# Transformer block: layer norm, rotary causal attention, projection, low-rank GELU MLP

A Trainium2 kernel in raw Bass, and a series of changes to it. Each change is traced through the code, then its result is given.

The kernel runs eight blocks of 1024 rows by 256 columns through normalisation, rotary causal attention in 32 groups of 12 slots, an output projection with normalisation and residual, and a low-rank GELU stage. In Python, `order_of_work` simulates the engines: it keeps a deque for each pair of engine and step name, takes the links between steps from `needs` (PE steps also need free banks), and gives each engine the step that can start earliest, with ties broken by due time. The engine functions then emit one fixed in-order list per engine. PE writes eight PSUM banks, ACT and DVE empty them, POOL does powers, rotations and residuals, and SP moves data. At run time only the written semaphore waits order the engines, so a wait is met only if the plan puts the raising step where it can be reached.

## The inputs

The reference program's inputs, by name, type and shape:

~~~text
L0_attn_x: float32 [8, 1024, 256]
L0_attn_qkv_w: float32 [768, 256]
L0_attn_qkv_b: float32 [768]
L0_attn_proj_w: float32 [256, 256]
L0_attn_proj_b: float32 [256]
L0_ffn_U1: float32 [256, 64]
L0_ffn_V1: float32 [64, 1024]
L0_ffn_b1: float32 [1024]
L0_ffn_U2: float32 [1024, 64]
L0_ffn_V2: float32 [64, 256]
L0_ffn_b2: float32 [256]
~~~

## The kernel

This version passes the check below. Parts that the changes do not touch are left out, as marked.

~~~python
import collections
import numpy as np
import concourse.bass as bass
from concourse import mybir
from contextlib import ExitStack
class Waits:
    def __init__(self, engine):
        self.engine, self.known = engine, {}
    def wait_ge(self, sem, value):
        if value > self.known.get(id(sem), 0):
            self.known[id(sem)] = value
            self.engine.wait_ge(sem, value)
NB, NT, D, FF, RK = 8, 1024, 256, 1024, 64
NG = 4 * NB
SLOTS, LAG, LEAD, LOAD = 12, 3, 15, 21
PER = 4 * SLOTS
TERMS_Q, TERMS_K = (0, 0, 1), (0, 1, 0)
WIDTHS = [(0, 0), (0, 1), (0, 2), (0, 3)] + [(1, j) for j in range(8)]
MAXES = [(2, 0), (6, 1), (3, 0), (1, 0), (4, 0), (5, 0), (6, 0), (5, 1), (7, 0), (7, 1), (0, 0), (4, 1)]
FIRST = [(t, 0) for t in range(4)] + [m for m in MAXES if m[0] >= 4]
ROWS, SHIFT = 48, 50
def width(s):
    c, j = WIDTHS[s]
    off = max(0, 128 * (j - 4 * c))
    return c, j, off, 512 - off
def reach(g, s):
    t, half = (MAXES if g else FIRST)[s]
    return t, half, 512 * half, 512 if (t >= 4 and half == 0) else 128 * (t % 4 + 1)
def diagonal(s):
    c, j = WIDTHS[s]
    return j >= 4 * c
def open_end(g, s):
    t, half, _, _ = reach(g, s)
    return t < 4 or half == 1
def units(n):
    return [(0, 1)] if n <= 256 else [(0,), (1,)]
UNITS = sum(len(units(width(s)[3])) for s in range(SLOTS))
STEPS = {(358, 1), (373, 0)} | {(374 + n // 2, 2 * (n % 2)) for n in range(13)} | {
# ... lines 39 to 66 left out
def post_times(b, c):
    z = PER * b + (46 if c == 0 else 52)
    at = [(z + k, ("att", b, c, k)) for k in range(2)] + [(z + 3 - c, ("proj", b, c, 0)), (z + 4, ("proj", b, c, 2))]
    at += [(z + 5 + j / 2, ("y_stats", b, c, j)) for j in range(4)]
    at += [(z + 6.5, (n, b, c)) for n in ("y_dev", "y_pow", "y_shift")]
    at += [(z + 8 + j / 2, ("y_rows", b, c, j)) for j in range(4)]
    return at + [(z + 10.5 + j / 2, ("residual", b, c, j)) for j in (0, 2)] + [(z + 11.5, ("store", b, c))]
TAKEN = ("xt", "qk", "values", "fold", "chain_turn", "ot", "att", "proj")
def due_times():
    at = [(20.5, ("fold",))]
    for b in range(NB):
        at += [(PER * (b - 1) - 20 + t if b else t, step) for t, step in prep_times(b)]
        at += post_times(b, 0) + post_times(b, 1)
        if b >= 2:
            at.append((PER * (b - 1) - 24, ("load_x", b)))
    for g in range(NG):
        if g:
            at.append((SLOTS * g - LOAD, ("load_group", g, None)))
        for s in range(SLOTS):
            t = SLOTS * g + s
            for u in range(len(units(reach(g, s)[3]))):
                at += [(t - LEAD + u / 2, (n, g, s, u)) for n in ("max", "max_out")]
            pairs = units(width(s)[3])
            for u in range(len(pairs)):
                at += [(t + u / 2, (n, g, s, u)) for n in ("score", "exp")]
            if diagonal(s):
                at.append((t + 1, ("select", g, s)))
            at.append((t + LAG + 0.25, ("product", g, s)))
            c, j = WIDTHS[s]
            if j == 4 * c + 3:
                at += [(t + LAG + 0.5, ("ot_copy", g, c)), (t + LAG + 1.5, ("ot", g, c))]
        z = SLOTS * (g + 1) - LEAD
        at += [(z, ("chain_a", g)), (z, ("chain_b", g)), (z + 0.5, ("chain_turn", g)), (z + 0.5, ("shift", g))]
    at += [(t, (step[0] + "_out",) + step[1:]) for t, step in at if step[0] in TAKEN]
    return sorted(at, key=lambda a: a[0])
# ... lines 102 to 112 left out
    def front_a(n):
        return [("f_stats", n), ("f_rows", n)] if n < 2 * NB else []
    def front_b(n):
        return [("f_turn", n, 0), ("f_turn", n, 1), ("f_u1", n)] if n < 2 * NB else []
    def back(i):
        js = (0, 1, 2, 3)
        return [("f_y", i, j) for j in js] + [("f_spread", i, js), ("f_norm", i, js, 0), ("f_norm", i, js, 1)]
# ... lines 120 to 138 left out
def forward_times():
    more = {"f_load": ("f_load", "f_zero", "f_fill"), "f_stats": ("f_stats", "f_pow"), "f_turn": ("f_turn", "f_turn_out"),
            "f_u1": ("f_u1", "f_u1_out"), "up": ("up", "gelu"), "f_y": ("f_y", "f_y_out"),
            "f_spread": ("f_spread", "f_ypow", "f_shift"), "f_norm": ("f_norm", "f_res", "f_store")}
    early = sorted(t + h / 4 for t, h in STEPS)
    at = []
    for n, steps in enumerate(forward_steps()):
        t = early[n] if n < len(early) else 400 + n / 4
        for what, *of in steps:
            at += [(t, (name, *of)) for name in more.get(what, (what,))]
            if what == "down" and of[1] == 7:
                at.append((t, ("q_out", of[0])))
            if what == "f_norm" and of[2] == 1 and of[0] + 5 < NB:
                at.append((t, ("f_next", of[0] + 5)))
    return at
def needs(step):
    what, *at = step
    if what == "load_x":
        return [("residual", at[0] - 3, 1, 2)]
    if what in ("ln_stats", "ln_dev", "ln_pow", "ln_shift", "ln_rows"):
        b, c = at[:2]
        last = (b, 0) if c else (b - 1, 1)
        return {"ln_stats": [("load_x", b), ("ln_dev", *last)], "ln_dev": [("ln_stats", b, c, 3), ("ln_shift", *last)],
                "ln_pow": [("ln_dev", b, c), ("ln_rows", *last, 3)], "ln_shift": [("ln_pow", b, c), ("ln_rows", *last, 3)],
                "ln_rows": [("ln_shift", b, c), ("xt", *last, 1)]}[what]
    if what == "xt":
        return [("ln_rows", *at[:2], 3)]
    if what == "xt_out":
        return [("xt", *at), ("values", at[0] - 1, 6)]
# ... lines 168 to 234 left out
    if what == "proj":
        return [("att_out", *at[:2], 1)]
    if what == "proj_out":
        return [("proj", *at), ("store", at[0] - 1, at[1]), ("fold_out",)]
    if what in ("y_stats", "y_dev", "y_pow", "y_shift", "y_rows", "residual", "store"):
        b, c = at[:2]
        return {"y_stats": [("proj_out", b, c, 2), ("y_dev", b - 1, 1)], "y_dev": [("y_stats", b, c, 3), ("y_shift", b - 1, 1)],
                "y_pow": [("y_dev", b, c), ("y_rows", b - 1, c, 3)], "y_shift": [("y_pow", b, c), ("y_rows", b - 1, c, 3)],
                "y_rows": [("y_shift", b, c)], "residual": [("y_rows", b, c, 3)], "store": [("residual", b, c, 2)]}[what]
    if what in ("fold_out",):
        return [("fold", *at)]
    return forward_needs(what, at)
def forward_needs(what, at):
# ... lines 248 to 254 left out
    if what == "f_rest":
        return [("product", NG - 1, SLOTS - 1)]
    if what == "f_next":
        return [("f_res", at[0] - 5, (0, 1, 2, 3), a) for a in range(2)] + [("store", at[0], c) for c in range(2)]
    if what == "f_stats":
        i = at[0] // 2
        return [("f_rows", at[0] - 1), ("f_fill",) if i < 3 else ("f_rest",) if i < 5 else ("f_next", i)]
    if what == "f_pow":
        return [("f_stats", *at)]
    if what == "f_rows":
        return [("f_pow", *at), ("f_turn", at[0] - 4, 1), ("f_weights",)]
    if what == "f_turn":
        n, k = at
        return [("f_rows", n), ("f_turn_out", n - 1 + k, 1 - k)]
    if what == "f_turn_out":
# ... lines 270 to 274 left out
        return [("f_u1", n)] + ([("up", (n - 4) // 2, n % 2, 7)] if n >= 4 else [])
    if what == "up":
        i, a, f = at
        n = 16 * i + 2 * f + a - 3
        return [("f_u1_out", 2 * i + a), ("exp", NG - 1, SLOTS - 1, 0), ("gelu", n // 16, n % 2, n % 16 // 2)]
    if what == "gelu":
        return [("up", *at), ("down", at[0] - 2, 7)]
    if what == "down":
        i, f = at
        return [("gelu", i, 1, f), ("q_out", i - 1)]
    if what == "q_out":
        return [("down", at[0], 7), ("f_y", at[0] - 2, 3)]
    if what == "f_y":
# ... lines 288 to 306 left out
TAKER = {}
# ... lines 308 to 315 left out
def rope_by(b, c, p):
    return "DVE" if b == 0 and c == p else "POOL"
def round_by(b, c, p):
    return "ACT" if b == 0 and c != p else "DVE"
def taker(step):
    what, *at = step
    if what in ("rope", "rest"):
        return rope_by(*at[:3])
    if what == "round":
        return round_by(*at)
    if what in ("f_norm", "f_res"):
        last = at[0] == NB - 1 and at[2] == 0
        return {"f_norm": ("DVE", "ACT"), "f_res": ("POOL", "DVE")}[what][last]
    return TAKER[what]
EMPTIES = {"max_out": "max", "exp": "score", **{name + "_out": name for name in TAKEN}}
FILLS = {source: name for name, source in EMPTIES.items()}
COST = {"xt": 440, "qk": 1730, "values": 1730, "fold": 870, "chain_turn": 110, "ot": 440, "att": 440, "proj": 1730,
# ... lines 333 to 337 left out
        "f_stats": 2500, "f_rows": 1900, "f_u1_out": 1450, "f_y_out": 1550, "f_spread": 1400, "f_shift": 170,
        "ln_pow": 1100, "select": 640, "y_pow": 1100, "residual": 1300, "f_pow": 1100, "f_ypow": 1600,
        "rope": 2400, "round": 750, "rest": 2360, "f_norm": 2600, "f_res": 2400,
        "load_x": 600, "send": 3300, "load_group": 5600, "shift": 2500, "store": 500, "f_load": 5000, "f_fill": 3000,
        "f_rest": 2400, "f_next": 1200, "f_store": 600}
LATE = {"PE": 270, "ACT": 160, "DVE": 60, "POOL": 60, "SP": 2500}
SWITCH = 100
def cost(step):
    what, *at = step
    if what in ("score", "max", "exp", "max_out"):
        n = width(at[1])[3] if what in ("score", "exp") else reach(*at[:2])[3]
        pairs = len(units(n)[at[2]])
        if what == "exp":
            return 80 + 830 * 2 * pairs * n // 1000
        if what == "max_out":
            return 150 + 1050 * 2 * pairs * n // 1000
        masked = what == "max" and open_end(*at[:2])
        return pairs * (10 * n // 24 + 15 + 85 * masked)
    if what == "product":
        return 40 * width(at[1])[3] // 24 + 25
    return COST[what]
def tiling(step):
    return {"score": "rows", "max": "rows", "product": "columns", "down": "columns"}.get(step[0], "whole")
def order_of_work():
    due, queues = {}, {}
    for t, step in due_times() + forward_times():
        due[step] = t
        queues.setdefault((taker(step), step[0]), collections.deque()).append(step)
    of = {}
# ... lines 367 to 376 left out
    def ready(step):
        t = known.get(step)
        if t is None:
            t = 0
            filled = FILLS.get(step[0])
            for need in needs(step) + (needs((filled,) + step[1:]) if filled else []):
                if need in due and need != step:
                    if need not in done:
                        return None
                    t = max(t, done[need])
            known[step] = t
        return t
# ... lines 389 to 406 left out
    while left:
        best = None
        for engine, heads in of.items():
            found = []
            for q in heads:
                if q:
                    t = ready(q[0])
                    if t is not None:
                        banks, there = ((), 0)
                        if engine == "PE":
                            got = room(q[0])
                            if got is None:
                                continue
                            banks, there = got
                        found.append((max(t, there, free[engine]), due[q[0]], q, banks))
            if found:
                start = min(f[0] for f in found)
                pick = min((f for f in found if f[0] <= start), key=lambda f: (f[1], f[0]))
                if best is None or pick[0] < best[0][0]:
                    best = pick, engine
        assert best is not None, "the plan stands still"
        (start, _, q, banks), engine = best
        step = q.popleft()
        took = cost(step)
        if engine == "PE":
            if tiling(step) != mode or start > free["PE"]:
                took += SWITCH
            mode = tiling(step)
            for i in banks:
                open_at[i] = None
            if banks:
                bank[step], after[step] = banks, list(dict.fromkeys(had[i] for i in banks if i in had))
                had.update(dict.fromkeys(banks, step))
        free[engine] = start + took
# ... lines 441 to 448 left out
def block_kernel(nc, x, w_qkv, b_qk, b_v, w_proj, b_proj, u1, v1, b1, u2, v2, b2,
                 tab_cos, tab_sin, tri, eye, out):
    fp32, bf16, fp32r = mybir.dt.float32, mybir.dt.bfloat16, mybir.dt.float32r
    ALU, ACT, AX = mybir.AluOpType, mybir.ActivationFunctionType, mybir.AxisListType
    EPS = 1e-5
    split = nc.dram_tensor("split_parts", (2, 2, 2, 16, 16, NT), fp32, kind="Internal").ap()
    mid = nc.dram_tensor("block_mid", (NB * NT, D), fp32, kind="Internal").ap()
# ... lines 456 to 458 left out
    ORDER, BANK, AFTER = order_of_work()
    NTH = {}
# ... lines 461 to 469 left out
    with ExitStack() as ctx:
        def sem(name):
            return ctx.enter_context(nc.semaphore(name))
        with ExitStack() as mem:
            def sb(name, shape, dt=fp32):
                return mem.enter_context(nc.sbuf_tensor(name, shape, dt))
            XH = sb("XH", [128, 4, D])
            XT = sb("XT", [128, 2, NT])
            EO = sb("EO", [128, 4, 512])
            TA = sb("TA", [128, 2, 512])
            TB = sb("TB", [128, 2, 512])
            PARTS = sb("PARTS", [128, 4, 512], fp32r)
            WQ = sb("WQ", [128, 2, 768])
            COS = sb("COS", [128, NT])
            SIN = sb("SIN", [128, NT])
            X = [sb("X0", [128, 8, D]), None, sb("X2", [128, 8, D])]
            QK = [None] * 3
            for i in (2, 0, 1):
                QK[i] = sb(f"QK{i}", [128, 2, 2, NT], fp32r)
            PB = [sb(f"PB{i}", [128, 4, 512]) for i in range(4)]
            V = [sb(f"V{i}", [128, 8, 16, 17]) for i in range(2)]
            BQ = sb("BQ", [128, 4])
            BQS = sb("BQS", [128, 4])
            BV = sb("BV", [128, 2])
            BVW = sb("BVW", [128, 2, 128])
            MASKQ = sb("MASKQ", [128, 2, 128], bf16)
            MASKK = sb("MASKK", [128, 2, 64], bf16)
            ST = sb("ST", [128, 4, 6])
            MV = sb("MV", [128, 4, 2])
            VE = sb("VE", [128, 4])
            RS = sb("RS", [128, 4])
            NM = sb("NM", [128, 4])
            M = [sb(f"M{i}", [128, 2, 2, 8]) for i in range(2)]
            MB = [sb(f"MB{i}", [128, 2, 2, 4]) for i in range(2)]
            NS = [sb(f"NS{i}", [128, 64], fp32r) for i in range(2)]
            NSROW = [sb(f"NSROW{i}", [64, 128]) for i in range(2)]
            X[1] = sb("X1", [128, 8, D])
            OT = sb("OT", [128, 512])
            AT = sb("AT", [128, 8, D])
            ATT = sb("ATT", [128, 2, 512])
            YS = [sb(f"Y{i}", [128, 4, D]) for i in range(2)]
            WP = sb("WP", [128, 2, D])
            BP = sb("BP", [128, D])
            IDF = sb("IDF", [128, 128])
            HALF = sb("HALF", [128, 4])
            ROW = sb("ROW", [1, 128])
            YST = [sb(f"YST{i}", [128, 4, 6]) for i in range(2)]
            YMV = [sb(f"YMV{i}", [128, 4, 2]) for i in range(2)]
            YVE = [sb(f"YVE{i}", [128, 4]) for i in range(2)]
            YRS = [sb(f"YRS{i}", [128, 4]) for i in range(2)]
            YNM = [sb(f"YNM{i}", [128, 4]) for i in range(2)]
            RC = sb("RC", [128, 4, 4])
        def sb(name, shape, dt=fp32):
            return ctx.enter_context(nc.sbuf_tensor(name, shape, dt))
        FP = [sb(f"F_P{i}", [128, 512], fp32r) for i in range(4)]
# ... lines 525 to 531 left out
        FIDF = sb("F_IDF", [128, 128])
        FHALF = sb("F_HALF", [128, 8])
        FST = sb("F_ST", [128, 4, 6])
        FMV = sb("F_MV", [128, 4, 2])
        FVE = sb("F_VE", [128, 4])
        FRS = sb("F_RS", [128, 4])
        FNM = sb("F_NM", [128, 4])
        FXT = sb("F_XT", [128, 2, 512])
        FXH = [sb(f"F_XH{i}", [128, 4, D]) for i in range(4)]
        V1S = FXH[3][:, :, :].rearrange("p a d -> p (a d)")
        X1 = [sb(f"F_X{i}", [128, 2, 4, D]) for i in range(3)]
        H = [sb("F_H0", [128, 2, 8, 512])]
        YF = [[sb(f"F_Y{n}{i}", [128, 8] + w) for n, w in (("ST", [6]), ("MV", [2]), ("VE", []), ("RS", []), ("NM", []))]
# ... lines 545 to 547 left out
        FQ = [sb(f"F_Q{i}", [128, 512]) for i in range(2)]
        FY = [sb(f"F_Y{i}", [128, 2, 4, D]) for i in range(2)]
        RING = ctx.enter_context(nc.psum_tensor("RING", [128, 6, 512], fp32))
        PV = ctx.enter_context(nc.psum_tensor("PV", [128, 512], fp32))
        MI = ctx.enter_context(nc.psum_tensor("MI", [128, 512], fp32))
        BANKS = [MI[:, :]] + [RING[:, i, :] for i in range(6)]
        TP, PP, QP = (RING[:, i, :] for i in (4, 5, 3))
        GP, YP = [RING[:, i, :] for i in range(3)], [PV, MI]
# ... lines 556 to 584 left out
        def x_there(b, c):
            return (s_x0, 16) if (b, c) == (0, 0) else (s_x[b % 3], 16 * (b // 3 + 1))
        def out_of(step):
            if step[0] == "max":
                return v_max, NTH[("max_out",) + step[1:]]
            if step[0] == "score":
                return a_exp, NTH[("exp",) + step[1:]]
            return o_mi[step[0]], NTH[(step[0] + "_out",) + step[1:]]
        def loaded(g):
            return s_ld[g % 3], 192 * (g // 3 + 1)
        def rotation(b, c, p):
            ta, tb = TA[:, :, :], TB[:, :, :]
            if rope_by(b, c, p) == "DVE":
                ta, tb = (Y[:, :, :].rearrange("p a d -> p (a d)").rearrange("p (a t) -> p a t", a=2) for Y in YS)
            return ta, tb
        def table(tab, c):
            return tab[:, 512 * c:512 * c + 512].unsqueeze(1).to_broadcast([128, 2, 512])
        def pair(p):
            return EO[:, 2 * p:2 * p + 2, :]
        def rounded(p):
            return PARTS[:, 2 * p:2 * p + 2, :]
        def ring(step, pairs, n):
            first = BANK[step][0] - 1
            return RING[:, first:first + 2, 0:len(pairs) * n].rearrange("p h (k n) -> p h k n", n=n)
        SCORED = [sum(len(units(width(i)[3])) for i in range(s + 1)) for s in range(SLOTS)]
        SELECTS = [sum(diagonal(i) for i in range(s + 1)) for s in range(SLOTS)]
# ... lines 611 to 625 left out
        def rest_of(e, w, b, c, p):
            w.wait_ge(c_hi[round_by(b, c, p)], NTH["round", b, c, p])
            e.tensor_tensor(pair(p), pair(p), rounded(p).bitcast(fp32), ALU.subtract).then_inc(r_l[rope_by(b, c, p)], 1)
        def round_waits(w, b, c, p):
            w.wait_ge(r_r[rope_by(b, c, p)], NTH["rope", b, c, p, 2] // 3)
            w.wait_ge(s_out[p], 64 * (SENT[b, c, p] - 1))
        def mid_done(i):
            return 16 * (i + 1)
        def sync(e):
# ... lines 635 to 656 left out
            def load_f(i):
                for c in range(2):
                    w.wait_ge(s_mid[c], mid_done(i))
                for a in range(2):
                    e.dma_start(X1[i % 5][:, a, :, :], mid_rows[2 * i + a]).then_inc(f_x[i % 5], 16)
            for step in ORDER["SP"]:
# ... lines 663 to 729 left out
                elif what == "f_rest":
                    w.wait_ge(p_pv, SLOTS * NG)
                    load_f(3)
                    load_f(4)
# ... lines 734 to 737 left out
                elif what == "f_store":
                    i, js, a = at
                    w.wait_ge(f_resv if i == NB - 1 and a == 0 else f_res, NTH["f_res", i, js, a])
                    rows = slice(js[0], js[-1] + 1)
                    e.dma_start(out_rows[2 * i + a][:, rows, :], FY[i % 2][:, a, rows, :]).then_inc(f_o[i % 2], 16)
            w.wait_ge(s_mid[0], 16 * NB)
            w.wait_ge(s_mid[1], 16 * NB)
            for k in range(2):
                w.wait_ge(f_o[k], 16 * sum(s[0] == "f_store" and s[1] % 2 == k for s in ORDER["SP"]))
        def tensor(e):
            w = Waits(e)
            w.wait_ge(s_wt, 32)
            def free(step):
                for before in AFTER[step]:
                    w.wait_ge(*out_of(before))
            def bank_of(step):
                free(step)
                return BANKS[BANK[step][0]]
            for step in ORDER["PE"]:
# ... lines 757 to 764 left out
                elif what == "qk":
                    b, c, m = at
                    w.wait_ge(o_mi["xt"], NTH["xt_out", b, c, 1])
                    w.wait_ge(s_wq, 16)
                    bank = bank_of(step)
                    for k in range(2):
                        ins = e.matmul(bank[:, :], WQ[:, k, 128 * m:128 * m + 128], XT[:, k, 512 * c:512 * c + 512],
                                       start=(k == 0), stop=(k == 1))
                    ins.then_inc(p_mi["qk"], 1)
                elif what == "values":
                    b, j0 = at
                    w.wait_ge(o_mi["xt"], NTH["xt_out", b, 1, 1])
                    m = bank_of(step)
                    for j in (j0, j0 + 1):
                        for k in range(2):
                            ins = e.matmul(m[:, 256 * (j - j0):256 * (j - j0) + 256], XT[:, k, 128 * j:128 * j + 128],
                                           WQ[:, k, 512:768], start=(k == 0), stop=(k == 1))
                    ins.then_inc(p_mi["values"], 1)
                elif what == "fold":
                    w.wait_ge(v_bvw, 1)
                    w.wait_ge(s_wp, 48)
                    m = bank_of(step)
                    for k in range(2):
                        ins = e.matmul(m[:, 0:D], BVW[:, k, :], WP[:, k, :], start=(k == 0), stop=(k == 1))
                    ins.then_inc(p_mi["fold"], 1)
                elif what == "max":
                    g, s, u = at
                    t, half, k0, n = reach(g, s)
                    if g == 0:
                        w.wait_ge(s_ld0, 192)
# ... lines 795 to 831 left out
                elif what == "product":
# ... lines 833 to 836 left out
                    if diagonal(s):
                        w.wait_ge(g_sel, 8 * g + SELECTS[s])
                    w.wait_ge(o_mi["values"], 4 * (b + 1))
                    w.wait_ge(v_pv0, 1)
                    w.wait_ge(a_ot, 2 * g + c)
                    for h in range(4):
                        ins = e.matmul(PV[32 * h:32 * h + 17, off:512], V[b % 2][:, j, 4 * (g % 4) + h, :],
                                       PB[(SLOTS * g + s) % 4][:, h, 0:n], start=(j == 0), stop=(j == 4 * c + 3))
                    ins.then_inc(p_pv, 1)
                elif what == "ot":
                    g, c = at
# ... lines 848 to 859 left out
                elif what == "proj":
                    b, c, q0 = at
                    w.wait_ge(o_mi["att"], NTH["att_out", b, c, 1])
                    m = bank_of(step)
                    for q in (q0, q0 + 1):
                        for k in range(2):
                            ins = e.matmul(m[:, 256 * (q - q0):256 * (q - q0) + 256], ATT[:, k, 128 * q:128 * q + 128],
                                           WP[:, k, :], start=(k == 0), stop=(k == 1))
                    ins.then_inc(p_mi["proj"], 1)
                elif what == "f_turn":
                    n, k = at
                    w.wait_ge(f_w, 160)
                    w.wait_ge(f_xh, n + 1)
                    if (n, k) == (0, 0):
# ... lines 874 to 885 left out
                elif what == "up":
                    i, a, f = at
                    w.wait_ge(f_v1s, 2)
                    w.wait_ge(f_lo, 2 * i + a + 1)
                    w.wait_ge(a_exp, UNITS * NG)
                    w.wait_ge(f_g, NTH[step] - 3)
                    m, p = GP[(NTH[step] - 1) % 3], FP[(2 * i + a) % 4]
# ... lines 893 to 903 left out
                elif what == "f_y":
                    i, j = at
                    w.wait_ge(f_q, i + 1)
                    w.wait_ge(a_ot, 2 * NG)
                    w.wait_ge(o_mi["proj"], 4 * NB)
                    w.wait_ge(f_y, NTH[step] - 2)
                    e.matmul(YP[j % 2][:, :], FQ[i % 2][:, 128 * j:128 * j + 128], V2[:, :],
                             start=True, stop=True).then_inc(f_v2, 1)
        def vector(e):
# ... lines 913 to 921 left out
            e.tensor_copy(BQS[:, 2:4], BQ[:, 2:4]).then_inc(v_cst, 1)
            for step in ORDER["DVE"]:
                what, *at = step
                if what == "ln_stats":
                    b, c, j = at
                    w.wait_ge(*x_there(b, c))
                    w.wait_ge(v_ag, NTH["ln_dev", b, c] - 1)
                    e.bn_stats(ST[:, j, :], X[b % 3][:, 4 * c + j, :]).then_inc(v_st, 1)
                elif what == "ln_dev":
                    b, c = at
                    w.wait_ge(v_st, NTH["ln_stats", b, c, 3])
                    w.wait_ge(g_rs, NTH["ln_dev", b, c] - 1)
                    w.wait_ge(v_nm, NTH["ln_dev", b, c] - 1)
                    for j in range(4):
                        ins = e.bn_aggr(MV[:, j, :], ST[:, j, :])
                    ins.then_inc(v_ag, 1)
                    w.wait_ge(v_ag, NTH["ln_dev", b, c])
                    e.tensor_scalar(VE[:, :], MV[:, :, 1], EPS, None, ALU.add).then_inc(v_ve, 1)
                elif what == "ln_shift":
                    b, c = at
                    w.wait_ge(g_rs, NTH["ln_dev", b, c])
                    w.wait_ge(a_xh, NTH["ln_rows", b, c, 0] - 1)
                    e.scalar_tensor_tensor(out=NM[:, :], in0=MV[:, :, 0], scalar=-1.0, in1=RS[:, :],
                                           op0=ALU.mult, op1=ALU.mult).then_inc(v_nm, 1)
                elif what == "rope":
                    rotate(e, w, *at)
# ... lines 948 to 953 left out
                elif what == "fold_weights":
# ... lines 955 to 958 left out
                    w.wait_ge(s_wp, 48)
                    e.tensor_copy(BVW[:, :, :], BV[:, :].unsqueeze(2).to_broadcast([128, 2, 128])).then_inc(v_bvw, 1)
                elif what == "fold_out":
                    w.wait_ge(p_mi["fold"], 1)
                    e.tensor_tensor(BP[:, :], MI[:, 0:D], BP[:, :], ALU.add).then_inc(o_mi["fold"], 1)
                elif what == "max_out":
                    g, s, u = at
                    t, half, k0, n = reach(g, s)
                    pairs = units(n)[u]
                    acc = (MB[g % 2][:, :, pairs[0]:pairs[-1] + 1, t - 4] if half else
                           M[g % 2][:, :, pairs[0]:pairs[-1] + 1, t])
                    w.wait_ge(p_max, NTH["max", g, s, u])
                    if g >= 2:
                        w.wait_ge(v_chain, 3 * (g - 1))
                    e.tensor_reduce(acc, ring(("max", g, s, u), pairs, n), AX.X, ALU.max).then_inc(v_max, 1)
                elif what == "chain_a":
                    g, = at
                    m = M[g % 2]
                    w.wait_ge(v_max, UNITS * (g + 1))
                    if g >= 2:
                        w.wait_ge(p_mi["chain_turn"], g - 1)
                    e.tensor_tensor(m[:, :, :, 4:8], m[:, :, :, 4:8], MB[g % 2][:, :, :, :], ALU.max).then_inc(v_chain, 1)
                    w.wait_ge(v_chain, 3 * g + 1)
                    e.tensor_scalar(NS[g % 2][:, 0:32], m[:, :, :, :].rearrange("p h k t -> p (h k t)"), -1.0, None,
# ... lines 983 to 1003 left out
                elif what == "proj_out":
                    b, c, q0 = at
                    w.wait_ge(p_mi["proj"], NTH["proj", b, c, q0])
                    w.wait_ge(o_mi["fold"], 1)
                    w.wait_ge(s_mid[c], 16 * b)
                    e.tensor_tensor(YS[c][:, q0, :], MI[:, 0:256], BP[:, :], ALU.add)
                    e.tensor_tensor(YS[c][:, q0 + 1, :], MI[:, 256:512], BP[:, :], ALU.add).then_inc(o_mi["proj"], 1)
                elif what == "y_stats":
                    b, c, j = at
                    w.wait_ge(o_mi["proj"], NTH["proj_out", b, c, 2])
                    w.wait_ge(v_yag, 2 * b)
                    e.bn_stats(YST[c][:, j, :], YS[c][:, j, :]).then_inc(v_yst, 1)
                elif what == "y_dev":
                    b, c = at
                    w.wait_ge(v_yst, NTH["y_stats", b, c, 3])
                    w.wait_ge(g_yrs, 2 * b)
                    w.wait_ge(v_ynm, 2 * b)
                    for j in range(4):
                        ins = e.bn_aggr(YMV[c][:, j, :], YST[c][:, j, :])
                    ins.then_inc(v_yag, 1)
                    w.wait_ge(v_yag, NTH["y_dev", b, c])
                    e.tensor_scalar(YVE[c][:, :], YMV[c][:, :, 1], EPS, None, ALU.add).then_inc(v_yve, 1)
                elif what == "y_shift":
                    b, c = at
                    w.wait_ge(g_yrs, NTH["y_dev", b, c])
                    if b:
                        w.wait_ge(a_yn, NTH["y_rows", b - 1, c, 3])
                    e.scalar_tensor_tensor(out=YNM[c][:, :], in0=YMV[c][:, :, 0], scalar=-1.0, in1=YRS[c][:, :],
                                           op0=ALU.mult, op1=ALU.mult).then_inc(v_ynm, 1)
                elif what == "f_zero":
                    w.wait_ge(o_mi["qk"], 8 * NB)
                    w.wait_ge(r_l["POOL"], max(NTH["rest", NB - 1, c, p] for c in range(2) for p in range(2)))
                    w.wait_ge(s_out[0], 64 * 2 * NB)
                    w.wait_ge(s_out[1], 64 * 2 * NB)
# ... lines 1038 to 1042 left out
                    w.wait_ge(f_v1s, 1)
                    e.tensor_tensor(V1B[:, :], V1S[:, :], V1A[:, :].bitcast(fp32), ALU.subtract).then_inc(f_v1s, 1)
                elif what == "f_stats":
                    n, = at
                    i, a = divmod(n, 2)
                    w.wait_ge(f_x[i % 5], 32 * (i // 5 + 1))
                    w.wait_ge(f_nm, n)
                    for j in range(4):
                        ins = e.bn_stats(FST[:, j, :], X1[i % 5][:, a, j, :])
                    ins.then_inc(f_st, 1)
                    w.wait_ge(f_st, n + 1)
                    for j in range(4):
                        ins = e.bn_aggr(FMV[:, j, :], FST[:, j, :])
# ... lines 1056 to 1058 left out
                elif what == "f_rows":
# ... lines 1060 to 1062 left out
                    e.scalar_tensor_tensor(out=FNM[:, :], in0=FMV[:, :, 0], scalar=-1.0, in1=FRS[:, :],
                                           op0=ALU.mult, op1=ALU.mult).then_inc(f_nm, 1)
                    w.wait_ge(f_nm, n + 1)
                    w.wait_ge(f_t, 2 * (n - 3))
                    w.wait_ge(f_v1s, 2)
# ... lines 1068 to 1071 left out
                elif what == "f_u1_out":
# ... lines 1073 to 1075 left out
                    if n >= 4:
                        w.wait_ge(f_v1, NTH["up", (n - 4) // 2, n % 2, 7])
                    e.tensor_copy(p[:, :], PP[:, :]).then_inc(f_hi, 1)
                    w.wait_ge(f_hi, n + 1)
                    e.tensor_tensor(p[64:128, :], PP[64:128, :], p[64:128, :].bitcast(fp32), ALU.subtract).then_inc(f_lo, 1)
                elif what == "f_y_out":
                    i, j = at
                    y = FY[i % 2]
                    w.wait_ge(p_pv, SLOTS * NG)
                    w.wait_ge(f_v2, NTH["f_y", i, j])
                    if i >= 2:
# ... lines 1087 to 1092 left out
                elif what == "f_spread":
                    i, js = at
                    YS_, YM, YV, _, _ = YF[i % 2]
# ... lines 1096 to 1105 left out
                elif what == "f_shift":
                    i, js = at
                    _, YM, _, YR, YN = YF[i % 2]
# ... lines 1109 to 1115 left out
                elif what == "f_norm":
                    i, js, a = at
                    y = FY[i % 2]
                    _, _, _, YR, YN = YF[i % 2]
# ... lines 1120 to 1130 left out
        def scalar(e):
            w = Waits(e)
            w.wait_ge(v_cst, 1)
            for step in ORDER["ACT"]:
# ... lines 1135 to 1141 left out
                elif what == "xt_out":
                    b, c, k = at
                    w.wait_ge(p_mi["xt"], NTH["xt", b, c, k])
                    w.wait_ge(p_mi["values"], 4 * b)
                    e.activation(XT[:, k, 512 * c:512 * c + 512], BANKS[BANK["xt", b, c, k][0]][:, :], ACT.Copy).then_inc(o_mi["xt"], 1)
                elif what == "qk_out":
                    b, c, m = at
                    w.wait_ge(p_mi["qk"], NTH["qk", b, c, m])
                    w.wait_ge(s_out[m // 2], 64 * (SENT[b, c, m // 2] - 1))
                    e.activation(EO[:, m, :], BANKS[BANK["qk", b, c, m][0]][:, :], ACT.Identity, bias=BQS[:, m:m + 1],
                                 scale=0.25 if m < 2 else 1.0).then_inc(o_mi["qk"], 1)
                elif what == "round":
                    b, c, p = at
                    round_waits(w, b, c, p)
                    e.activation(rounded(p), pair(p), ACT.Copy).then_inc(c_hi["ACT"], 1)
                elif what == "values_out":
                    b, j0 = at
                    w.wait_ge(p_mi["values"], NTH["values", b, j0])
                    if b >= 2:
                        w.wait_ge(p_pv, PER * (b - 1))
                    e.activation(V[b % 2][:, j0:j0 + 2, :, 0:16],
                                 BANKS[BANK["values", b, j0][0]][:, :].rearrange("p (j h d) -> p j h d", j=2, h=16),
                                 ACT.Copy).then_inc(o_mi["values"], 1)
                elif what == "chain_turn_out":
                    g, = at
# ... lines 1167 to 1170 left out
                elif what == "exp":
# ... lines 1172 to 1174 left out
                    buf = PB[(SLOTS * g + s) % 4][:, :, 0:n].rearrange("p (k h) n -> p h k n", h=2)
                    w.wait_ge(p_score, NTH["score", g, s, u])
                    w.wait_ge(p_pv, SLOTS * g + s - 3)
                    e.activation(buf[:, :, pairs[0]:pairs[-1] + 1, :], ring(("score", g, s, u), pairs, n), ACT.Exp).then_inc(a_exp, 1)
                elif what == "ot_copy":
                    g, c = at
                    w.wait_ge(p_pv, SLOTS * g + (4 if c == 0 else 12))
                    w.wait_ge(p_mi["ot"], 2 * g + c)
                    e.activation(OT[:, :], PV[:, :], ACT.Copy).then_inc(a_ot, 1)
                elif what == "att_out":
                    b, c, k = at
                    w.wait_ge(p_mi["att"], NTH["att", b, c, k])
                    w.wait_ge(p_mi["proj"], 2 * (2 * b + c))
                    e.activation(ATT[:, k, :], MI[:, :], ACT.Copy).then_inc(o_mi["att"], 1)
                elif what == "y_rows":
                    b, c, j = at
                    w.wait_ge(v_ynm, NTH["y_dev", b, c])
                    e.activation(YS[c][:, j, :], YS[c][:, j, :], ACT.Identity,
                                 scale=YRS[c][:, j:j + 1], bias=YNM[c][:, j:j + 1]).then_inc(a_yn, 1)
                elif what == "f_turn_out":
                    n, k = at
                    w.wait_ge(f_t, 2 * n + k + 1)
                    w.wait_ge(f_u1, n)
                    e.activation(FXT[:, k, :], TP[:, :], ACT.Copy).then_inc(f_xt, 1)
                elif what == "gelu":
                    i, a, f = at
                    w.wait_ge(p_pv, SLOTS * NG)
                    w.wait_ge(f_w, 160)
                    w.wait_ge(f_v1, NTH["up", i, a, f])
                    w.wait_ge(f_u2, i - 1)
                    e.activation(H[i % 2][:, a, f, :], GP[(NTH["up", i, a, f] - 1) % 3][:, :], ACT.Gelu_apprx_tanh,
                                 bias=B1[:, f:f + 1]).then_inc(f_g, 1)
                elif what == "q_out":
# ... lines 1208 to 1220 left out
        def gpsimd(e):
# ... lines 1222 to 1227 left out
            for step in ORDER["POOL"]:
                what, *at = step
                if what == "ln_pow":
                    b, c = at
                    w.wait_ge(v_ve, NTH["ln_dev", b, c])
                    w.wait_ge(a_xh, 4 * (NTH["ln_dev", b, c] - 1))
                    e.tensor_tensor(RS[:, :], VE[:, :], HALF[:, :], ALU.pow).then_inc(g_rs, 1)
                elif what == "rope":
# ... lines 1236 to 1244 left out
                elif what == "y_pow":
                    b, c = at
                    w.wait_ge(v_yve, NTH["y_dev", b, c])
                    if b:
                        w.wait_ge(a_yn, NTH["y_rows", b - 1, c, 3])
                    e.tensor_tensor(YRS[c][:, :], YVE[c][:, :], HALF[:, :], ALU.pow).then_inc(g_yrs, 1)
                elif what == "residual":
                    b, c, j0 = at
# ... lines 1253 to 1261 left out
                elif what == "f_ypow":
                    i, js = at
                    rows = slice(js[0], js[-1] + 1)
                    _, _, YV, YR, _ = YF[i % 2]
# ... lines 1266 to 1281 left out
def kernel(**inputs):
# ... lines 1283 to 1286 left out
    H, HD, N = 16, 16, 1024
    def pairs(w):
        return [w.reshape(H, HD // 2, 2, -1)[:, :, p].reshape(128, -1) for p in range(2)]
# ... lines 1290 to 1296 left out
    given = {
# ... lines 1298 to 1309 left out
        "tab_cos": np.tile(np.cos(angle).T.astype(np.float32), (H, 1)),
        "tab_sin": np.tile(np.sin(angle).T.astype(np.float32), (H, 1)),
# ... lines 1312 to 1315 left out
    for name, v in given.items():
        v = np.ascontiguousarray(v)
        arrays[name] = v
        args.append(nc.dram_tensor(name, v.shape, mybir.dt.from_np(v.dtype), kind="ExternalInput").ap())
    out = nc.dram_tensor("out", (8, 1024, 256), mybir.dt.float32, kind="ExternalOutput").ap()
# ... lines 1321 to 1324 left out
~~~

## The check

Each version is built for the chip and then run in the instruction-level simulator with its race detector on. The run must end, and the outputs must be finite and agree with the reference within bounds. A version can fail by a data race (a PSUM bank conflict among them), a semaphore race, a deadlock, NaN or inf, wrong values, a read of memory that it has not written, or a refusal by the build. The simulator fills memory that was never written with NaN and refuses most reads of bytes that still belong to an earlier tile.

## Change 1, to the kernel above

This one passes the check and is taken as given; a later change starts from it.

~~~diff
--- before.py
+++ after.py
@@ -1016,8 +1016,7 @@
                 elif what == "y_dev":
                     b, c = at
                     w.wait_ge(v_yst, NTH["y_stats", b, c, 3])
-                    w.wait_ge(g_yrs, 2 * b)
-                    w.wait_ge(v_ynm, 2 * b)
+                    w.wait_ge(g_yrs, NTH["y_dev", b, c] - 1)
                     for j in range(4):
                         ins = e.bn_aggr(YMV[c][:, j, :], YST[c][:, j, :])
                     ins.then_inc(v_yag, 1)
@@ -1046,7 +1045,6 @@
                     n, = at
                     i, a = divmod(n, 2)
                     w.wait_ge(f_x[i % 5], 32 * (i // 5 + 1))
-                    w.wait_ge(f_nm, n)
                     for j in range(4):
                         ins = e.bn_stats(FST[:, j, :], X1[i % 5][:, a, j, :])
                     ins.then_inc(f_st, 1)
~~~

## Change 2, to the kernel above

~~~diff
--- before.py
+++ after.py
@@ -1011,7 +1011,6 @@
                 elif what == "y_stats":
                     b, c, j = at
                     w.wait_ge(o_mi["proj"], NTH["proj_out", b, c, 2])
-                    w.wait_ge(v_yag, 2 * b)
                     e.bn_stats(YST[c][:, j, :], YS[c][:, j, :]).then_inc(v_yst, 1)
                 elif what == "y_dev":
                     b, c = at
~~~

y_stats no longer waits for v_yag at 2 * b before bn_stats writes YST. Two things are to be checked: whether the DVE order places the previous block's y_dev for the same c ahead of each y_stats that rewrites YST[c], and whether y_dev's own wait on v_yag already makes its bn_aggr reads of YST complete before that rewrite.

The planner still holds `"y_stats": [("proj_out", b, c, 2), ("y_dev", b - 1, 1)]`. The `y_dev` steps share one DVE deque, and `post_times` gives them due times 48b + 52.5 for c = 0 and 48b + 58.5 for c = 1, so they stand as (0,0), (0,1), (1,0) and on. `y_dev(b-1,1)` is number 2b, and `y_dev(b-1,0)`, number 2b - 1, stands before it. Both are therefore ahead of every `y_stats(b,c,j)` on DVE, and for each c the previous reader of `YST[c]` comes first.

After its four `bn_aggr`, each `y_dev` has `w.wait_ge(v_yag, NTH["y_dev", b, c])` in front of the `tensor_scalar` that writes `YVE[c]`. `v_yag` rises once per `y_dev`, on the last `bn_aggr`. In `y_dev(b-1,1)` this wait asks for 2b, the same semaphore and the same count as the dropped line.

Every `bn_stats` of block b is issued on DVE behind that wait, so whatever the dropped wait ordered is ordered already, and `Waits` had emitted nothing for it. For b = 0 the dropped value was 0 and asked for nothing. `YST[c]` is rewritten only after it has been read.

Verdict: it passes the check.

Result: the version passed the check.

## Change 3, to the kernel above

This one passes the check and is taken as given; a later change starts from it.

~~~diff
--- before.py
+++ after.py
@@ -278,7 +278,7 @@
         n = 16 * i + 2 * f + a - 3
         return [("f_u1_out", 2 * i + a), ("exp", NG - 1, SLOTS - 1, 0), ("gelu", n // 16, n % 2, n % 16 // 2)]
     if what == "gelu":
-        return [("up", *at), ("down", at[0] - 2, 7)]
+        return [("up", *at), ("down", at[0] - 2, 7)] + ([("product", NG - 1, SLOTS - 1)] if at[0] else [])
     if what == "down":
         i, f = at
         return [("gelu", i, 1, f), ("q_out", i - 1)]
@@ -341,7 +341,7 @@
         "load_x": 600, "send": 3300, "load_group": 5600, "shift": 2500, "store": 500, "f_load": 5000, "f_fill": 3000,
         "f_rest": 2400, "f_next": 1200, "f_store": 600}
 LATE = {"PE": 270, "ACT": 160, "DVE": 60, "POOL": 60, "SP": 2500}
-SWITCH = 100
+SWITCH, LOAD_ROWS, STAY, SLACK = 200, 100, 1.5, 0
 def cost(step):
     what, *at = step
     if what in ("score", "max", "exp", "max_out"):
@@ -352,12 +352,13 @@
         if what == "max_out":
             return 150 + 1050 * 2 * pairs * n // 1000
         masked = what == "max" and open_end(*at[:2])
-        return pairs * (10 * n // 24 + 15 + 85 * masked)
+        return pairs * (10 * n // 24 + 15 + 170 * masked)
     if what == "product":
         return 40 * width(at[1])[3] // 24 + 25
     return COST[what]
 def tiling(step):
-    return {"score": "rows", "max": "rows", "product": "columns", "down": "columns"}.get(step[0], "whole")
+    return {"score": "rows", "max": "rows", "product": "columns", "down": "columns"}.get(
+        step[0], "columns" if step[0] in ("qk", "values", "fold", "proj") else "whole")
 def order_of_work():
     due, queues = {}, {}
     for t, step in due_times() + forward_times():
@@ -418,10 +419,13 @@
                             if got is None:
                                 continue
                             banks, there = got
-                        found.append((max(t, there, free[engine]), due[q[0]], q, banks))
+                        t, press = max(t, there, free[engine]), due[q[0]]
+                        if engine == "PE" and tiling(q[0]) == mode:
+                            press -= STAY
+                        found.append((t, press, q, banks))
             if found:
                 start = min(f[0] for f in found)
-                pick = min((f for f in found if f[0] <= start), key=lambda f: (f[1], f[0]))
+                pick = min((f for f in found if f[0] <= start + (SLACK if engine == "PE" else 0)), key=lambda f: (f[1], f[0]))
                 if best is None or pick[0] < best[0][0]:
                     best = pick, engine
         assert best is not None, "the plan stands still"
@@ -429,8 +433,10 @@
         step = q.popleft()
         took = cost(step)
         if engine == "PE":
-            if tiling(step) != mode or start > free["PE"]:
+            if tiling(step) != mode:
                 took += SWITCH
+            elif start > free["PE"]:
+                took += LOAD_ROWS
             mode = tiling(step)
             for i in banks:
                 open_at[i] = None
@@ -768,8 +774,9 @@
                     w.wait_ge(s_wq, 16)
                     bank = bank_of(step)
                     for k in range(2):
-                        ins = e.matmul(bank[:, :], WQ[:, k, 128 * m:128 * m + 128], XT[:, k, 512 * c:512 * c + 512],
-                                       start=(k == 0), stop=(k == 1))
+                        for r in range(0, 128, 32):
+                            ins = e.matmul(bank[r:r + 32, :], WQ[:, k, 128 * m + r:128 * m + r + 32],
+                                           XT[:, k, 512 * c:512 * c + 512], start=(k == 0), stop=(k == 1))
                     ins.then_inc(p_mi["qk"], 1)
                 elif what == "values":
                     b, j0 = at
@@ -777,15 +784,18 @@
                     m = bank_of(step)
                     for j in (j0, j0 + 1):
                         for k in range(2):
-                            ins = e.matmul(m[:, 256 * (j - j0):256 * (j - j0) + 256], XT[:, k, 128 * j:128 * j + 128],
-                                           WQ[:, k, 512:768], start=(k == 0), stop=(k == 1))
+                            for r in range(0, 128, 32):
+                                ins = e.matmul(m[r:r + 32, 256 * (j - j0):256 * (j - j0) + 256],
+                                               XT[:, k, 128 * j + r:128 * j + r + 32], WQ[:, k, 512:768],
+                                               start=(k == 0), stop=(k == 1))
                     ins.then_inc(p_mi["values"], 1)
                 elif what == "fold":
                     w.wait_ge(v_bvw, 1)
                     w.wait_ge(s_wp, 48)
                     m = bank_of(step)
                     for k in range(2):
-                        ins = e.matmul(m[:, 0:D], BVW[:, k, :], WP[:, k, :], start=(k == 0), stop=(k == 1))
+                        for r in range(0, 128, 32):
+                            ins = e.matmul(m[r:r + 32, 0:D], BVW[:, k, r:r + 32], WP[:, k, :], start=(k == 0), stop=(k == 1))
                     ins.then_inc(p_mi["fold"], 1)
                 elif what == "max":
                     g, s, u = at
@@ -863,8 +873,9 @@
                     m = bank_of(step)
                     for q in (q0, q0 + 1):
                         for k in range(2):
-                            ins = e.matmul(m[:, 256 * (q - q0):256 * (q - q0) + 256], ATT[:, k, 128 * q:128 * q + 128],
-                                           WP[:, k, :], start=(k == 0), stop=(k == 1))
+                            for r in range(0, 128, 32):
+                                ins = e.matmul(m[r:r + 32, 256 * (q - q0):256 * (q - q0) + 256],
+                                               ATT[:, k, 128 * q + r:128 * q + r + 32], WP[:, k, :], start=(k == 0), stop=(k == 1))
                     ins.then_inc(p_mi["proj"], 1)
                 elif what == "f_turn":
                     n, k = at
@@ -1198,7 +1209,8 @@
                     e.activation(FXT[:, k, :], TP[:, :], ACT.Copy).then_inc(f_xt, 1)
                 elif what == "gelu":
                     i, a, f = at
-                    w.wait_ge(p_pv, SLOTS * NG)
+                    if i:
+                        w.wait_ge(p_pv, SLOTS * NG)
                     w.wait_ge(f_w, 160)
                     w.wait_ge(f_v1, NTH["up", i, a, f])
                     w.wait_ge(f_u2, i - 1)
~~~

## Change 4, on top of change 3

~~~diff
--- before.py
+++ after.py
@@ -784,10 +784,8 @@
                     m = bank_of(step)
                     for j in (j0, j0 + 1):
                         for k in range(2):
-                            for r in range(0, 128, 32):
-                                ins = e.matmul(m[r:r + 32, 256 * (j - j0):256 * (j - j0) + 256],
-                                               XT[:, k, 128 * j + r:128 * j + r + 32], WQ[:, k, 512:768],
-                                               start=(k == 0), stop=(k == 1))
+                            ins = e.matmul(m[:, 256 * (j - j0):256 * (j - j0) + 256], XT[:, k, 128 * j:128 * j + 128],
+                                           WQ[:, k, 512:768], start=(k == 0), stop=(k == 1))
                     ins.then_inc(p_mi["values"], 1)
                 elif what == "fold":
                     w.wait_ge(v_bvw, 1)
~~~

The values matmuls return from four 32-column pieces to one full-width matmul per j and k, while tiling still labels the step "columns". Two things are to be checked: whether that label feeds only the planner's order and costs and no emitted instruction, and whether the second j's start flag leaves the first j's finished 256 columns intact until values_out reads the bank.

`tiling` is called in `tiling(q[0]) == mode`, `tiling(step) != mode` and `mode = tiling(step)`, all inside `order_of_work`. The `values` branch of `tensor` passes `e.matmul` only operands and flags. None of the planner's inputs changes, so `ORDER`, `BANK` and `AFTER` are those of the version it starts from. One step now issues 4 matmuls in place of 16 but still raises `p_mi["values"]` once, so counts such as `4 * b` in `xt_out` keep their meaning. Row r of the output is still column `128 * j + r` of `XT`.

Each matmul writes 128 partitions by 256 fp32, which is half of a 2 KiB bank. The second j has `start` set at k = 0. The Trainium skill's PSUM page states that this clears the `has_written` bits of the whole bank on the written quadrants and leaves the data alone.

The first j has issued both its k by then, and no later matmul of the step addresses columns 0 to 255. The second j overwrites 256 to 511 at k = 0 and adds at k = 1. Matmuls complete in program order, as the TensorE page says, so the increment on the last one covers all four, and `values_out` reads a full bank.

Verdict: it passes the check.

Result: the version passed the check.

## Change 5, on top of change 1

~~~diff
--- before.py
+++ after.py
@@ -158,7 +158,7 @@
     if what in ("ln_stats", "ln_dev", "ln_pow", "ln_shift", "ln_rows"):
         b, c = at[:2]
         last = (b, 0) if c else (b - 1, 1)
-        return {"ln_stats": [("load_x", b), ("ln_dev", *last)], "ln_dev": [("ln_stats", b, c, 3), ("ln_shift", *last)],
+        return {"ln_stats": [("load_x", b)], "ln_dev": [("ln_stats", b, c, 3), ("ln_pow", *last)],
                 "ln_pow": [("ln_dev", b, c), ("ln_rows", *last, 3)], "ln_shift": [("ln_pow", b, c), ("ln_rows", *last, 3)],
                 "ln_rows": [("ln_shift", b, c), ("xt", *last, 1)]}[what]
     if what == "xt":
@@ -238,7 +238,7 @@
         return [("proj", *at), ("store", at[0] - 1, at[1]), ("fold_out",)]
     if what in ("y_stats", "y_dev", "y_pow", "y_shift", "y_rows", "residual", "store"):
         b, c = at[:2]
-        return {"y_stats": [("proj_out", b, c, 2), ("y_dev", b - 1, 1)], "y_dev": [("y_stats", b, c, 3), ("y_shift", b - 1, 1)],
+        return {"y_stats": [("proj_out", b, c, 2)], "y_dev": [("y_stats", b, c, 3)],
                 "y_pow": [("y_dev", b, c), ("y_rows", b - 1, c, 3)], "y_shift": [("y_pow", b, c), ("y_rows", b - 1, c, 3)],
                 "y_rows": [("y_shift", b, c)], "residual": [("y_rows", b, c, 3)], "store": [("residual", b, c, 2)]}[what]
     if what in ("fold_out",):
@@ -258,9 +258,9 @@
         return [("f_res", at[0] - 5, (0, 1, 2, 3), a) for a in range(2)] + [("store", at[0], c) for c in range(2)]
     if what == "f_stats":
         i = at[0] // 2
-        return [("f_rows", at[0] - 1), ("f_fill",) if i < 3 else ("f_rest",) if i < 5 else ("f_next", i)]
+        return [("f_fill",)] if i < 3 else [("f_rest",)] if i < 5 else [("f_next", i)]
     if what == "f_pow":
-        return [("f_stats", *at)]
+        return [("f_stats", *at), ("f_rows", at[0] - 1)]
     if what == "f_rows":
         return [("f_pow", *at), ("f_turn", at[0] - 4, 1), ("f_weights",)]
     if what == "f_turn":
@@ -925,13 +925,11 @@
                 if what == "ln_stats":
                     b, c, j = at
                     w.wait_ge(*x_there(b, c))
-                    w.wait_ge(v_ag, NTH["ln_dev", b, c] - 1)
                     e.bn_stats(ST[:, j, :], X[b % 3][:, 4 * c + j, :]).then_inc(v_st, 1)
                 elif what == "ln_dev":
                     b, c = at
                     w.wait_ge(v_st, NTH["ln_stats", b, c, 3])
                     w.wait_ge(g_rs, NTH["ln_dev", b, c] - 1)
-                    w.wait_ge(v_nm, NTH["ln_dev", b, c] - 1)
                     for j in range(4):
                         ins = e.bn_aggr(MV[:, j, :], ST[:, j, :])
                     ins.then_inc(v_ag, 1)
@@ -1011,7 +1009,6 @@
                 elif what == "y_stats":
                     b, c, j = at
                     w.wait_ge(o_mi["proj"], NTH["proj_out", b, c, 2])
-                    w.wait_ge(v_yag, 2 * b)
                     e.bn_stats(YST[c][:, j, :], YS[c][:, j, :]).then_inc(v_yst, 1)
                 elif what == "y_dev":
                     b, c = at
~~~

The planner's links from statistics steps to earlier ones are loosened, and the v_ag, v_nm and v_yag waits guarding ln_stats, ln_dev and y_stats go. Two things are to be checked: whether MV and FMV stay unwritten until the previous ln_shift and f_rows have read them, and whether ST and YST stay unwritten until the previous ln_dev and y_dev have read them.

`MV` is one buffer for all halves. `ln_shift` reads it, and the next `ln_dev` now waits only for `v_st` and `g_rs` before `bn_aggr` writes it. `g_rs` comes from the `ln_pow` that `ln_shift` itself waits for, so it does not cover that read. `f_stats(n)` has lost its need for `f_rows(n-1)`, so `FMV` is open too. Both places lie behind the first `ln_dev`.

`ST` is also one buffer. `ln_stats(0,1,0)` needs only `load_x` 0 and waits only for `x_there`, a DMA semaphore. After `ln_stats(0,0,3)` it can start at once, whereas `ln_dev(0,0)` needs that step's result, so the picker places it in front of `ln_dev(0,0)`. It rewrites `ST[:, 0, :]`, which `ln_stats(0,0,0)` wrote. The first wait on `v_st` stands in `ln_dev(0,0)`, behind it, so no semaphore orders the two writes.

`YST[c]` holds: `proj_out(b,c,2)` needs the store of (b-1,c), which leads back through `y_rows` to `y_dev(b-1,c)`. `ST` is met first. Even in strict order, `ln_dev(0,0)` would aggregate statistics of the other half.

Verdict: it fails with a data race.

Result: the version failed with a data race.

~~~text
RaceCondition: Single-core race (core 0)
WRITE(ST) without proper synchronization with prior op WRITE(ST) which is DVE instruction #9, but this WRITE is only synchronized with DVE instructions through #0.
Prior Instruction I-11380 : DVE BNStats wait:S[s_x_first]>=16 out=[dt.float32@ST_set:[[24, 128], [1, 6]]] in=[dt.float32@X0_set:[[2048, 128], [1, 256]]]  update:S[v_stats]++1
Current Instruction I-11385 : DVE BNStats wait:S[s_x0]>=16 out=[dt.float32@ST_set:[[24, 128], [1, 6]]] in=[dt.float32@X0_set+1024:[[2048, 128], [1, 256]]]  update:S[v_stats]++1
~~~

## Change 6, on top of change 2

~~~diff
--- before.py
+++ after.py
@@ -931,7 +931,6 @@
                     b, c = at
                     w.wait_ge(v_st, NTH["ln_stats", b, c, 3])
                     w.wait_ge(g_rs, NTH["ln_dev", b, c] - 1)
-                    w.wait_ge(v_nm, NTH["ln_dev", b, c] - 1)
                     for j in range(4):
                         ins = e.bn_aggr(MV[:, j, :], ST[:, j, :])
                     ins.then_inc(v_ag, 1)
~~~

ln_dev no longer waits for v_nm, the count raised by earlier ln_shift steps, before bn_aggr rewrites MV. Two things are to be checked: whether the previous ln_shift's read of MV is ordered ahead of that bn_aggr by the DVE queue alone, and whether the remaining g_rs wait keeps VE from being rewritten before the previous ln_pow on POOL has read it.

`ln_shift` reads `MV[:, :, 0]` and raises `v_nm`. Every `ln_dev` writes the same `MV`. Take `ln_dev(1,0)`, the third: it still waits for `v_st` at 12 and `g_rs` at 2. The second count is `ln_pow(0,1)`, for which `ln_shift(0,1)` waits itself, so it does not show that `ln_shift(0,1)` has read.

`v_st` at 12 is `ln_stats(1,0,3)`. In `needs`, these statistics want `load_x` 1 and `ln_dev(0,1)`. `ln_shift(0,1)` wants `ln_pow(0,1)`, cost 1100 on POOL, which itself waits for `ln_rows(0,0,3)`. That gap gives DVE room to place the four statistics first, then `ln_shift(0,1)`, then `ln_dev(1,0)`. In that order the `v_st` wait reaches only what stands before `ln_shift(0,1)`. Queue order is left, and the Trainium skill's VectorE page says the drain between operations is no data-visibility fence. Its measured cases are reads after writes, but the check's detector asks for a semaphore here too.

`VE` is read by `ln_pow`, which raises `g_rs`. The kept wait at `NTH["ln_dev", b, c] - 1` stands before the `tensor_scalar` that rewrites `VE`, so that buffer holds. The write of `MV` by `ln_dev(1,0)` races with the read by `ln_shift(0,1)`.

Verdict: it fails with a data race.

Result: the version failed with a data race.

~~~text
RaceCondition: Single-core race (core 0)
WRITE(MV) without proper synchronization with prior op READ(MV) which is DVE instruction #36, but this WRITE is only synchronized with DVE instructions through #35.
Prior Instruction I-11418 : DVE TensorScalarPtr wait:S[a_xhat]>=4 out=[dt.float32@NM_set:[[4, 128], [1, 4]]] in=[dt.float32@MV_set:[[8, 128], [2, 4]], -1, dt.float32@RS_set:[[4, 128], [1, 4]]] op0=AluOpType.mult reverse0=False op1=AluOpType.mult reverse1=False apply_transpose=False is_tensor_scalar_addr=False is_scalar_tensor_tensor=True is_tensor_tensor_scan=False negate_second_output=False  update:S[v_shift]++1
Current Instruction I-11420 : DVE BNStatsAggregate wait:S[v_stats]>=12 out=[dt.float32@MV_set:[[8, 128], [1, 2]]] in=[dt.float32@ST_set:[[24, 128], [1, 6]]] 
~~~
